# A change to a kernel

A Trainium2 kernel in raw Bass. Each change is traced through the code before it is run; then its result is given, and at the end why.

## The inputs

From the reference program:

~~~python
kernel_name = 'mk_xattn_ffn_d1_seqx_r4_9196b7'
~~~

The reference program's inputs, by name, type and shape:

~~~text
x: float32 [4, 512, 512]
ctx_1024: float32 [4, 512, 256]
L0_xattn_in_proj_w: float32 [512, 256]
L0_xattn_conv_w: float32 [512, 1, 4]
L0_xattn_conv_b: float32 [512]
L0_xattn_x_proj_w: float32 [48, 512]
L0_xattn_dt_proj_w: float32 [512, 16]
L0_xattn_dt_proj_b: float32 [512]
L0_xattn_A_log: float32 [512, 16]
L0_xattn_D: float32 [512]
L0_ffn_gate_w: float32 [16, 512]
L0_ffn_w_gate_up: float32 [16, 512, 704]
L0_ffn_w_down: float32 [16, 352, 512]
L0_ffn_shared_gate_up: float32 [512, 1408]
L0_ffn_shared_down: float32 [704, 512]
~~~

## The kernel

This version passes the check below. Parts that the changes do not touch are left out, as marked.

~~~python
import concourse.bass as bass
from concourse import mybir
from contextlib import ExitStack
F32 = mybir.dt.float32
I32 = mybir.dt.int32
U32 = mybir.dt.uint32
F32R = mybir.dt.float32r
ALU = mybir.AluOpType
ACT = mybir.ActivationFunctionType
AX = mybir.AxisListType
P = 128
B, L = 4, 512
DM, H = 256, 512
DT, NE = H // P, 16
NS, RK = 16, 16
NX = RK + 2 * NS
I = 352
IT = [(0, 128), (128, 128), (256, 96)]
KH = H // P
T = B * L
NT = T // P
TB = L // P
K = 2
UNITS = T * K // P + NE - 1
# ... lines 25 to 27 left out
GRP = 4
NG = NS // GRP
STEPS = DT * NS
RING_H, RING_G = 3, 8
# ... lines 32 to 48 left out
def sums_before(i, n):
    full = DT - 1
    slots = i * NS if not paired(i) else full * NS + (i - full) * (NS - len(PAIRED))
    return slots + n - sum(first_of_pair(i, m) for m in range(n))
def program(nc, x, ctxT, inT, convw, convb, xpT, dtT, dtb, alog, dskip, gateT, wgu, wdn, sgu, sdn, out):
    bc_d = nc.dram_tensor("bc_scratch", [B, 2 * NS, L], F32, kind="Internal").ap()
    u_d = nc.dram_tensor("u_scratch", [B, P, DT, L], F32, kind="Internal").ap()
    dt_d = nc.dram_tensor("dt_scratch", [B, P, DT, L], F32, kind="Internal").ap()
    sz_d = nc.dram_tensor("silu_z_scratch", [T, H], F32, kind="Internal").ap()
    x1_d = nc.dram_tensor("x1_scratch", [T, H], F32, kind="Internal").ap()
    xn_d = nc.dram_tensor("xn_scratch", [T + SPARE, H], F32, kind="Internal").ap()
    def batch_rows(t, b):
        return t[bass.ds(b * L, L), :].rearrange("(t p) h -> p t h", p=P)
    with ExitStack() as stack:
        def sb(name, shape, dt=F32):
            return stack.enter_context(nc.sbuf_tensor(name, shape, dt))
        def sem(name):
            return stack.enter_context(nc.semaphore(name))
        bank = [stack.enter_context(nc.psum_tensor(f"bank{i}", [P, 512], F32)) for i in range(8)]
        XIN, XDB, DTP = bank[0:2], bank[2], bank[4:8]
        HS, Y, GU, YO, TP = bank[0:3], bank[3], bank[4:6], bank[6], bank[7]
        G, U = GU
# ... lines 71 to 81 left out
        c_alog = sb("c_alog", [P, DT, NS])
        c_a = sb("c_a", [P, DT, NS])
        c_d = sb("c_d", [P, DT])
        c_gate = sb("c_gate", [P, KH, NE])
        ws_gu = sb("ws_gu", [P, KH, 4 * I])
        ws_dn = sb("ws_dn", [P, 2, 3, H])
        logits = sb("logits", [P, NT + 1, NE])
        halves = sb("halves", [P, TB])
        pre = ExitStack()
        def psb(name, shape, dt=F32):
            return pre.enter_context(nc.sbuf_tensor(name, shape, dt))
        p_ctx = psb("p_ctx", [P, 2, L])
        p_in = psb("p_in", [P, 2, H])
        p_xp = psb("p_xp", [P, DT, NX])
        p_dtw = psb("p_dtw", [RK, H])
        p_acc = psb("p_acc", [P, DT, L])
        p_u = psb("p_u", [P, DT, L])
        p_xd = psb("p_xd", [NX, L])
        p_abs = psb("p_abs", [P, 2, L])
        p_e = psb("p_e", [P, DT, L])
        p_relu = psb("p_relu", [P, DT, L])
        p_ln = psb("p_ln", [P, DT, L])
        p_ser = psb("p_ser", [P, DT, L])
        p_mask = psb("p_mask", [P, DT, L], I32)
        p_dt = psb("p_dt", [P, DT, L])
        p_x = psb("p_x", [P, TB, H])
        p_sz = psb("p_sz", [P, TB, H])
        p_st = psb("p_st", [P, TB, 6])
        p_mv = psb("p_mv", [P, TB, 2])
        p_ve = psb("p_ve", [P, TB])
        p_rs = psb("p_rs", [P, TB])
        p_nm = psb("p_nm", [P, TB])
        pre.close()
        scan = ExitStack()
# ... lines 116 to 123 stand in the diff
        e_y = sb("e_y", [P, 2, H])
# ... lines 125 to 131 stand in the diff
        f_ve = sb("f_ve", [P, TB])
        f_rs = sb("f_rs", [P, TB])
        f_nm = sb("f_nm", [P, TB])
        f_xn = sb("f_xn", [P, 2, H])
        f_xnT = sb("f_xnT", [P, TB, H])
        f_sg = sb("f_sg", [P, 2, I])
        f_h = sb("f_h", [P, 2, I])
        f_hT = sb("f_hT", [P, 2, 3, P])
        slots = ExitStack()
        def msb(name, shape, dt=F32):
            return slots.enter_context(nc.sbuf_tensor(name, shape, dt))
        m_u = msb("m_u", [P, 2, L])
        m_dt = msb("m_dt", [P, 2, L])
        m_w = msb("m_w", [P, 1, L])
        m_x = msb("m_x", [P, 2, TB, P])
        m_sz = msb("m_sz", [P, 2, L])
        m_y = msb("m_y", [P, L])
        slots.close()
        r_mx = sb("r_mx", [P, NT])
        r_e = sb("r_e", [P, NT, NE])
        r_sum = sb("r_sum", [P, NT])
        r_inv = sb("r_inv", [P, NT])
        r_s = sb("r_s", [P, NT, NE])
        r_top = sb("r_top", [P, NT, 8])
        r_ix = sb("r_ix", [P, NT, 8], U32)
        r_ixf = sb("r_ixf", [P, NT, K])
        r_m = sb("r_m", [P, K, NT, NE])
        r_ms = sb("r_ms", [P, NT, NE])
        r_tot = sb("r_tot", [P, NE, NT])
        r_res = sb("r_res", [P, NE, NT])
        r_inc = sb("r_inc", [P, NE, NT])
        r_cmp = sb("r_cmp", [P, NE, NT])
        r_nt = sb("r_nt", [P, NE])
        r_end = sb("r_end", [P, NE])
        r_base = sb("r_base", [P, NE])
        r_pos = sb("r_pos", [P, NT, NE])
        r_mp = sb("r_mp", [P, K, NT, NE])
        r_p = sb("r_p", [P, K, NT])
        r_pi = sb("r_pi", [P, K, NT], I32)
        r_qi = sb("r_qi", [P, K, NT], I32)
        r_ri = sb("r_ri", [P, K, NT], I32)
        r_q = sb("r_q", [P, K, NT])
        r_r = sb("r_r", [P, K, NT])
        r_tok = sb("r_tok", [P, K, NT])
        r_w = sb("r_w", [P, K, NT])
        t_exp = sb("t_exp", [P, UNITS + 1])
        t_expi = sb("t_expi", [P, UNITS + 1], I32)
        t_end = sb("t_end", [P, NE], I32)
        t_tok = sb("t_tok", [P, UNITS + 2], I32)
        t_w = sb("t_w", [P, UNITS + 1])
        e_sg = sb("e_sg", [P, I])
        e_h = sb("e_h", [P, 3 * P])
        beyond = sb("beyond", [P, BEYOND])
        both = ExitStack()
        bcs = both.enter_context(nc.sbuf_tensor("bcs", [P, 2, NS, L], F32))
        Bs, Cs = bcs[:, 0], bcs[:, 1]
        both.close()
        flat = dbu[:, :, :].rearrange("p n l -> p (n l)")
        r_ohr = flat[:, 0:K * NT * P].rearrange("p (c j) -> p c j", j=P)
        o = K * NT * P
        r_rhs = flat[:, o:o + K * NT * 2 * UNITS].rearrange("p (c v u) -> p c v u", v=2, u=UNITS)
        r_ohq = gs[:, :, :].rearrange("p n l -> p (n l)")[:, 0:K * NT * UNITS].rearrange("p (c u) -> p c u", u=UNITS)
# ... lines 194 to 204 stand in the diff
            z_var z_rstd z_norm sz_ready sz_stored a_exp a_ready pool_step tap_done zstat_done soft_done dummy_ready
            u0_loaded u1_loaded d0_loaded d1_loaded x0_loaded x1_loaded s0_loaded s1_loaded
            b0_loaded b1_loaded b2_loaded b3_loaded c0_loaded c1_loaded c2_loaded c3_loaded
            w_ready dbu_ready exp_done scan_done g_ready pair_ready ymm_done y_taken yT_ready x1_ready x1_stored
# ... lines 209 to 215 stand in the diff
        (const_loaded, weights_loaded, ctx_loaded, z_loaded, consts_made, tables_made,
         xin_ready, acc_ready, conv_done, u_ready, u_stored, xd_ready, xd_copied, bc_stored,
         dtp_ready, dtp_free, abs_done, e_ready, ln_ready, ser_ready, dt_ready, dt_stored,
         z_var, z_rstd, z_norm, sz_ready, sz_stored, a_exp, a_ready, pool_step, tap_done, zstat_done, soft_done,
         dummy_ready) = [s[n] for n in names[:34]]
        u_loaded = [s["u0_loaded"], s["u1_loaded"]]
        d_loaded = [s["d0_loaded"], s["d1_loaded"]]
        x_loaded = [s["x0_loaded"], s["x1_loaded"]]
        s_loaded = [s["s0_loaded"], s["s1_loaded"]]
        b_loaded = [s[f"b{q}_loaded"] for q in range(NG)]
        c_loaded = [s[f"c{q}_loaded"] for q in range(NG)]
        at = names.index("w_ready")
        (w_ready, dbu_ready, exp_done, scan_done, g_ready, pair_ready, ymm_done, y_taken, yT_ready, x1_ready, x1_stored,
         xt0_loaded, xt1_loaded, xt2_loaded, xt3_loaded, var_ready, rstd_ready, norm_ready, xn_ready, xn0_stored, xn1_stored, xnT_ready, xnT_copied, lg_ready,
         lg_copied, gate_ready, up_ready, sg_ready, h_ready, hT_ready, hT_copied, down_ready, down_added,
         out_stored, trash_stored, rt_max, rt_exp, rt_mask, rt_rank, rt_oh, rt_table,
# ... lines 232 to 239 stand in the diff
        (ex_ready, exT_copied, eg_ready, eu_ready, esg_ready, eh_ready, ehT_ready, ehT_copied,
         ey_ready, ey_taken, scattered, gated_done, tstat_done, route_step, idx_step, waits_passed) = [s[n] for n in names[at:at + 16]]
        block = stack.enter_context(nc.Block())
        def held(eng):
            eng.sem_inc(waits_passed)
        def from_one(eng, count):
            eng.sem_inc(count, 1)
        def pre_finished(eng):
            for stored in (u_stored, bc_stored, dt_stored, sz_stored):
                eng.wait_ge(stored, 1 + 16 * B)
        @block.sync
        def _(sp):
            for count in (u_stored, sz_stored, bc_stored, dt_stored, out_stored, xn0_stored, xn1_stored):
                from_one(sp, count)
            for dst, src in ((p_in[:], inT.rearrange("(t p) n -> p t n", p=P)), (c_conv[:], convw), (c_convb[:], convb),
                             (p_xp[:], xpT.rearrange("(t p) n -> p t n", p=P)), (p_dtw[:], dtT), (c_dtb[:], dtb),
                             (c_alog[:], alog), (c_d[:], dskip), (c_gate[:], gateT.rearrange("(t p) n -> p t n", p=P))):
                sp.dma_start(dst, src).then_inc(const_loaded, 16)
            def load_ctx(b):
                sp.dma_start(p_ctx[:], ctxT[bass.ds(b, 1)].rearrange("a (t p) l -> p (a t) l", p=P)).then_inc(ctx_loaded, 16)
            def load_x(b):
                sp.dma_start(p_x[:], batch_rows(x, b)).then_inc(z_loaded, 16)
            def dt_store(b):
                sp.wait_ge(dt_ready, 1 + b * DT + DT)
                sp.dma_start(dt_d[bass.ds(b, 1)].rearrange("a p t l -> p (a t) l"), p_dt[:]).then_inc(dt_stored, 16)
            def step(b, last=False):
# ... lines 266 to 269 left out
                sp.dma_start(u_d[bass.ds(b, 1)].rearrange("a p t l -> p (a t) l"), p_u[:]).then_inc(u_stored, 16)
# ... lines 271 to 275 left out
                sp.dma_start(bc_d[bass.ds(b, 1)].rearrange("a n l -> (a n) l"), p_xd[RK:NX, :]).then_inc(bc_stored, 16)
            def load_bc(b, g, which):
                dst, row, done = ((Bs, 0, b_loaded), (Cs, NS, c_loaded))[which]
                src = bc_d[bass.ds(b, 1), row + g * GRP:row + (g + 1) * GRP, :].rearrange("a n l -> a (n l)")
                sp.dma_start(dst[:, g * GRP:(g + 1) * GRP, :].rearrange("p n l -> p (n l)"),
                             src.to_broadcast([P, GRP * L])).then_inc(done[g], 16)
# ... lines 282 to 284 left out
            for c in range(2):
                for t, (r, n) in enumerate(IT):
                    sp.dma_start(ws_dn[0:n, c, t, :], sdn[c * I + r:c * I + r + n, :]).then_inc(weights_loaded, 16)
# ... lines 288 to 291 left out
            with sp.Fori(1, B - 1) as b:
# ... lines 293 to 299 left out
            def load_dtu(b, q):
                par = q % 2
                sp.dma_start(m_dt[:, par, :], dt_d[bass.ds(b, 1), :, q, :].rearrange("a p l -> p (a l)")).then_inc(d_loaded[par], 16)
                sp.dma_start(m_u[:, par, :], u_d[bass.ds(b, 1), :, q, :].rearrange("a p l -> p (a l)")).then_inc(u_loaded[par], 16)
            def load_xsz(b, q):
                par = q % 2
                sp.dma_start(m_x[:, par], batch_rows(x, b)[:, :, q * P:(q + 1) * P]).then_inc(x_loaded[par], 16)
                sp.dma_start(m_sz[:, par], sz_d[bass.ds(b * L + q * P, P), :]).then_inc(s_loaded[par], 16)
# ... lines 308 to 315 left out
            def x1_store(b, q, i):
                sp.wait_ge(x1_ready, i + 1)
                held(sp)
                sp.dma_start(batch_rows(x1_d, b)[:, :, q * P:(q + 1) * P], m_x[:, q % 2]).then_inc(x1_stored, 16)
            def xt_load(j, jb):
                sp.wait_ge(x1_stored, jb * 16 * DT + 16 * DT)
                sp.dma_start(xt[:, j[1], :], x1_d[bass.ds(j[0] * P, P), :]).then_inc(xt_loaded[j[1]], 16)
            def xn_store(j):
                sp.wait_ge(xn_ready, j[0] + 1)
                sp.dma_start(xn_d[bass.ds(j[0] * P + SPARE, P), :], f_xn[:, j[1] % 2, :]).then_inc(xn_stored[j[1] % 2], 16)
            def out_store(f):
                sp.wait_ge(down_added, 1 + f[0] + 1)
                sp.dma_start(out[bass.ds(f[0] * P, P), :], xt[:, (f[1] + 2) % 4, :]).then_inc(out_stored, 16)
            def slot(b, q, rows, last=False):
# ... lines 330 to 335 left out
                if more:
                    sp.wait_ge(y_taken, i)
                    held(sp)
# ... lines 339 to 345 left out
                if more:
                    sp.wait_ge(x1_stored, i * 16)
                    held(sp)
                    load_xsz(nb, nq)
                if rows:
                    sp.wait_ge(out_stored, 1 + j[0] * 16)
                    held(sp)
                    if q == 0:
                        xt_load(j, b - 1)
                    if q < TB - 1:
                        xt_load((j[0] + 1, q + 1), b - 1)
                if new_bc:
                    for g in range(NG):
                        sp.wait_ge(g_ready, i * NS + g * GRP + GRP)
                        load_bc(b + 1, g, 1)
                        if rows and g == 2:
                            out_store(j)
                            xn_store(j)
                elif rows:
                    out_store(j)
                    xn_store(j)
            for q in range(DT):
                slot(0, q, False)
            with sp.Fori(1, B - 1) as b:
                for q in range(DT):
                    slot(b, q, True)
            for q in range(DT):
# ... lines 373 to 381 stand in the diff
            for q in range(2):
                xt_load((first + q, q), B - 1)
            out_store((first, 0))
            sp.wait_ge(out_stored, 1 + (first + 1) * 16)
            xt_load((first + 2, 2), B - 1)
            xn_store((first, 0))
            out_store((first + 1, 1))
            sp.wait_ge(out_stored, 1 + (first + 2) * 16)
# ... lines 390 to 411 stand in the diff
        @block.tensor
        def _(pe):
            mm = nc.tensor.matmul
            for count in (xin_ready, xnT_ready, hT_ready, down_ready, eu_ready, ey_ready):
                from_one(pe, count)
            pe.wait_ge(const_loaded, 16 * 9)
            pe.wait_ge(consts_made, 6)
            def project(b):
                pe.wait_ge(ctx_loaded, b * 16 + 16)
                for q in range(DT):
                    pe.wait_ge(conv_done, b * DT + q + 1)
                    for t in range(2):
                        last = mm(XIN[q % 2][:], p_in[:, t, q * P:(q + 1) * P], p_ctx[:, t, :], start=t == 0, stop=t == 1)
                    last.then_inc(xin_ready, 1)
                pe.wait_ge(xd_copied, 1 + b)
                for q in range(DT):
                    pe.wait_ge(u_ready, b * DT + q + 1)
                    last = mm(XDB[0:NX, :], p_xp[:, q, :], p_u[:, q, :], start=q == 0, stop=q == DT - 1)
                last.then_inc(xd_ready, 1)
                pe.wait_ge(xd_copied, 1 + b + 1)
                for q in range(DT):
                    if not isinstance(b, int):
                        pe.wait_ge(dtp_free, (b - 1) * DT + q + 1)
                    mm(DTP[q][:], p_dtw[:, q * P:(q + 1) * P], p_xd[0:RK, :], start=True, stop=True).then_inc(dtp_ready, 1)
            project(0)
            with pe.Fori(1, B) as b:
# ... lines 438 to 441 left out
            def y_sum(b, q, n):
                i, k = b * DT + q, q * NS + n
# ... lines 444 to 449 left out
                else:
                    pe.wait_ge(g_ready, i * NS + n + 1)
                mm(Y[:], ident[:], gs[:, k % RING_G, :], start=n == 0, stop=n == NS - 1).then_inc(ymm_done, 1)
# ... lines 453 to 459 left out
            def xn_turn(j, x1_count):
# ... lines 461 to 463 left out
                for t in range(KH):
                    last = nc.tensor.transpose(TP[:, t * P:(t + 1) * P], f_xn[:, j[1] % 2, t * P:(t + 1) * P], ident[:])
                last.then_inc(xnT_ready, 1)
            def router(f, copied):
                pe.wait_ge(xnT_copied, 1 + copied)
                pe.wait_ge(lg_copied, 1 + f[0])
                for t in range(KH):
                    last = mm(TP[:, 0:NE], f_xnT[:, (f[1] + 3) % 4, t * P:(t + 1) * P], c_gate[:, t, :], start=t == 0, stop=t == KH - 1)
                last.then_inc(lg_ready, 1)
            def shared(f):
                at = (f[1] + 2) % 4
                lhs = [f_xnT[:, at, t * P:(t + 1) * P] for t in range(KH)]
                def rows_in(c, half):
                    dst, off, done = GU[c], half * 2 * I + c * I, (gate_ready, up_ready)[half]
                    def piece(ts):
                        if ts[0] == 0 and half == 0:
# ... lines 480 to 483 left out
                        elif ts[0] == 0:
                            pe.wait_ge(sg_ready, 2 * f[0] + c + 1)
                        for t in ts:
                            last = mm(dst[:, 0:I], lhs[t], ws_gu[:, t, off:off + I], start=t == 0, stop=t == KH - 1)
                        if ts[-1] == KH - 1:
                            last.then_inc(done, 1)
                    return [lambda: piece([0, 1]), lambda: piece([2, 3])]
                def turn(c):
                    pe.wait_ge(h_ready, 1 + 2 * f[0] + c + 1)
                    for t, (r, n) in enumerate(IT):
                        last = nc.tensor.transpose(GU[c][0:n, t * P:(t + 1) * P], f_h[:, c, r:r + n], ident[:])
                    last.then_inc(hT_ready, 1)
                def down(c, t):
# ... lines 497 to 500 left out
                    n = IT[t][1]
                    last = mm(YO[:], f_hT[0:n, c, t, :], ws_dn[0:n, c, t, :], start=c == 0 and t == 0, stop=c == 1 and t == 2)
# ... lines 503 to 506 left out
            def slot(b, q, rows):
# ... lines 508 to 518 left out
                for n in range(NS):
# ... lines 520 to 528 left out
            with pe.Fori(1, B) as b:
# ... lines 530 to 550 left out
            mm(RANK[:, 0:NT * NE], upper[:], ms, start=True, stop=True).then_inc(rt_rank, 1)
            mm(TOT[:, 0:NT * NE], ones[:], ms, start=True, stop=True).then_inc(rt_rank, 1)
            whole((NT, 0))
            for c in range(K * NT):
                if c % 8 == 0:
                    pe.wait_ge(rt_oh, c // 8 + 1)
                last = mm(TABLE[:, 0:2 * UNITS], r_ohr[:, c, :], r_rhs[:, c, :, :].rearrange("p v u -> p (v u)"),
                          start=c == 0, stop=c == K * NT - 1)
            last.then_inc(rt_table, 1)
            def x_turn(k, par, loads):
                pe.wait_ge(gx_loaded[par], loads)
                pe.wait_ge(exT_copied, k)
                for t in range(KH):
                    last = nc.tensor.transpose(TX[:, t * P:(t + 1) * P], e_x[:, par, t * P:(t + 1) * P], ident[:])
                last.then_inc(ex_ready, 1)
            def expert_of(k):
                e = pe.value_load(t_expi[0:1, bass.ds(k, 1)], min_val=0, max_val=NE - 1)
                return e, e % 2
            def in_parts(dst, lhs, rhs, first, final):
                (a_hi, a_lo), (w_hi, w_lo) = lhs, rhs
                mm(dst, a_hi, w_hi, start=first, stop=False)
                mm(dst, a_hi, w_lo, start=False, stop=False)
                return mm(dst, a_lo, w_hi, start=False, stop=final)
            def up(k, par, half, e, ring):
                if half == 0:
                    pe.wait_ge(xT_split, k + 1)
                    pe.wait_ge(gu_split, e + 1)
                dst, done, free = ((G, eg_ready, esg_ready), (U, eu_ready, eu_taken))[half]
                pe.wait_ge(free, k)
                for t in range(KH):
                    w = [a[:, bass.ds(ring, 1), t, half * I:(half + 1) * I].rearrange("p a n -> p (a n)") for a in (e_gu_hi, e_gu_lo)]
                    rows = [a[:, par, t * P:(t + 1) * P] for a in (e_xT_hi, e_xT_lo)]
                    last = in_parts(dst[:, 0:I], rows, w, t == 0, t == KH - 1)
                last.then_inc(done, 1)
            def h_turn(k):
                pe.wait_ge(eh_ready, k + 1)
                pe.wait_ge(ehT_copied, k)
                for t in range(3):
# ... lines 589 to 601 stand in the diff
                piece()
            x_turn(0, 0, 16)
            for piece in rest[SPLIT - 2:]:
                piece()
            pe.wait_ge(hT_copied, 1 + 2 * (NT + 2))
            pe.wait_ge(h_ready, 1 + 2 * (NT + 2))
            pe.wait_ge(down_added, 1 + NT + 2)
            pe.wait_ge(tables_ready, 1)
            def step(k, par, loads):
                static = isinstance(k, int)
                if not static or k > 1:
                    before = expert_of(k - 2)
                now = expert_of(k)
                if not static or k < UNITS - 1:
                    x_turn(k + 1, 1 - par, loads)
                up(k, par, 0, *now)
                if not static or k > 1:
                    down(k - 2, *before)
                if not static or k:
                    h_turn(k - 1)
                up(k, par, 1, *now)
            step(0, 0, 16)
            step(1, 1, 32)
            with pe.Fori(1, UNITS // 2) as r:
                for half in range(2):
                    step(r * 2 + half, half, (r + half) * 16 + 16)
# ... lines 628 to 632 left out
        def _(act):
# ... lines 634 to 641 left out
            def silus(b):
# ... lines 643 to 652 left out
                f(p_xd[:], XDB[0:NX, :], ACT.Copy).then_inc(xd_copied, 1)
# ... lines 654 to 668 left out
            with act.Fori(1, B) as b:
# ... lines 670 to 678 left out
            def decay(b, q, n):
                k = q * NS + n
# ... lines 681 to 685 left out
            def gate(fx, c):
                act.wait_ge(gate_ready, 2 * fx[0] + c + 1)
                act.wait_ge(h_ready, 1 + 2 * fx[0])
                f(f_sg[:, c, :], GU[c][:, 0:I], ACT.Silu).then_inc(sg_ready, 1)
            def hT_copy(fx, c):
                act.wait_ge(hT_ready, 1 + 2 * fx[0] + c + 1)
                act.wait_ge(down_ready, 1 + fx[0])
                f(f_hT[:, c, 0:2, :], GU[c][:, 0:2 * P].rearrange("p (t j) -> p t j", t=2), ACT.Copy)
                f(f_hT[0:96, c, 2, :], GU[c][0:96, 2 * P:3 * P], ACT.Copy).then_inc(hT_copied, 1)
# ... lines 695 to 699 left out
            def xnT_copy(j, past):
                act.wait_ge(xnT_ready, 1 + j[0] + 1)
                act.wait_ge(down_ready, 1 + past)
                f(f_xnT[:, j[1], :], TP[:], ACT.Copy).then_inc(xnT_copied, 1)
            def slot(b, q, rows):
                j = ((b - 1) * DT + q, q)
                for n in range(NS):
# ... lines 707 to 723 left out
            with act.Fori(1, B) as b:
# ... lines 725 to 743 left out
            xn_of(2)
            xnT_of(2)
            xn_of(3)
            whole((first + 2, 2))
            xnT_of(3)
            act.wait_ge(rt_max, 1)
            f(r_e[:], r_e[:], ACT.Exp).then_inc(rt_exp, 1)
            whole((first + 3, 3))
            whole((NT, 0))
            gate((NT + 1, 1), 0)
            gate((NT + 1, 1), 1)
            def x_copy(k, par):
                act.wait_ge(ex_ready, k + 1)
                if k:
                    act.wait_ge(xT_split, k)
                if k > 1:
                    act.wait_ge(eu_ready, 1 + k - 1)
                f(e_xT[:], TX[:], ACT.Copy)
                f(e_xT_hi[:, par, :], TX[:], ACT.Copy).then_inc(exT_copied, 1)
            def gate_of(k):
                act.wait_ge(eg_ready, k + 1)
                if k:
                    act.wait_ge(eh_ready, k)
                f(e_sg[:], G[:, 0:I], ACT.Silu).then_inc(esg_ready, 1)
            def up_of(k):
                act.wait_ge(eu_ready, 1 + k + 1)
# ... lines 770 to 781 stand in the diff
                    act.wait_ge(scattered, (k - 1) * 16)
                f(e_y[:, par, :], YO[:], ACT.Identity, scale=t_w[:, k:k + 1], bias=zero[:]).then_inc(ey_taken, 1)
            def step(k, par):
                if k < UNITS - 1:
                    x_copy(k + 1, 1 - par)
                gate_of(k)
                if k > 1:
                    weigh(k - 2, par)
                if k:
                    h_copy(k - 1)
                up_of(k)
            act.wait_ge(tables_ready, 1)
            x_copy(0, 0)
            hT_copy((NT + 1, 1), 0)
            hT_copy((NT + 1, 1), 1)
            for k in range(UNITS):
                step(k, k % 2)
            weigh(UNITS - 2, 1)
            h_copy(UNITS - 1)
            weigh(UNITS - 1, 0)
        @block.gpsimd
        def _(pool):
            g = nc.gpsimd
            g.memset(ident[:], 0.0).then_inc(pool_step, 1)
            g.memset(ones[:], 1.0).then_inc(consts_made, 1)
            g.memset(halves[:], -0.5).then_inc(consts_made, 1)
# ... lines 808 to 821 left out
            def series(b):
                for q in range(DT):
                    pool.wait_ge(e_ready, b * DT + q + 1)
                    held(pool)
# ... lines 826 to 829 left out
            with pool.Fori(1, B) as b:
# ... lines 831 to 834 left out
            def slot(b, q, rows):
# ... lines 836 to 842 left out
                for gr in range(NG):
# ... lines 844 to 846 left out
                    if not (isinstance(b, int) and i == 0):
                        pool.wait_ge(scan_done, (i - 1) * NS + gr * GRP + GRP)
                    part_ = dbu[:, gr * GRP:(gr + 1) * GRP, :]
                    w = m_w[:, 0:1, :].to_broadcast([P, GRP, L])
# ... lines 851 to 855 left out
            def pair(i, q, gr):
                n = gr * GRP + GRP - 1
                k = q * NS + n
                pool.wait_ge(g_ready, i * NS + n + 1)
                first, second = gs[:, (k - 1) % RING_G, :], gs[:, k % RING_G, :]
# ... lines 861 to 864 left out
            for q in range(DT):
                slot(0, q, False)
            with pool.Fori(1, B) as b:
                for q in range(DT):
                    slot(b, q, True)
            for gr in PAIRED:
                pair(B * DT - 1, DT - 1, gr)
            for q in range(TB):
                rstd((NT - TB + q, q))
            pool.wait_ge(tables_ready, 1)
            for par in range(2):
                pool.wait_ge(xn_stored[par], 1 + 16 * (NT // 2))
            pool.wait_ge(trash_stored, 16 * (SPARE // P))
            def gather(k):
                par = k % 2
                if k > 1:
                    pool.wait_ge(ex_ready, k - 1)
                    pool.wait_ge(gx_loaded[par], k // 2 * 16)
                pool.indirect_dma_start(e_x[:, par, :], None, xn_d, bass.IndirectOffsetOnAxis(ap=t_tok[:, k:k + 1], axis=0)).then_inc(gx_loaded[par], 16)
            def split_rows(k):
                par = k % 2
                pool.wait_ge(exT_copied, k + 1)
                g.tensor_tensor(e_xT_lo[:, par, :], e_xT[:], e_xT_hi[:, par, :].bitcast(F32), ALU.subtract).then_inc(xT_split, 1)
            def hidden_of(k):
                pool.wait_ge(esg_ready, k + 1)
                pool.wait_ge(eu_taken, k + 1)
# ... lines 891 to 899 stand in the diff
                pool.wait_ge(ey_taken, 1 + k + 1)
                pool.indirect_dma_start(out, bass.IndirectOffsetOnAxis(ap=t_tok[:, k:k + 1], axis=0), e_y[:, k % 2, :], None,
                                        compute_op=ALU.add).then_inc(scattered, 16)
            gather(0)
            gather(1)
            g.memset(e_h[:, I:3 * P], 0.0)
            split_rows(0)
            gather(2)
            pool.wait_ge(out_stored, 1 + 16 * (NT + 2))
            for k in range(UNITS):
                if k < UNITS - 1:
# ... lines 911 to 923 stand in the diff
        def _(dve):
            v = nc.vector
            for count in (dt_ready, h_ready, down_added, lg_copied, ey_taken):
                from_one(dve, count)
            dve.wait_ge(const_loaded, 16 * 9)
            dve.wait_ge(a_exp, 1)
            v.tensor_scalar(c_a[:], c_a[:], -1.0, None, ALU.mult).then_inc(a_ready, 1)
            dve.sem_inc(conv_done, 2)
            def z_stats(b):
                dve.wait_ge(z_loaded, b * 16 + 16)
                for t in range(TB):
                    last = v.bn_stats(p_st[:, t, :], p_x[:, t, :])
                last.then_inc(zstat_done, 1)
                dve.wait_ge(zstat_done, b * 2 + 1)
                dve.wait_ge(sz_ready, 1 + b * TB)
                held(dve)
                for t in range(TB):
                    last = v.bn_aggr(p_mv[:, t, :], p_st[:, t, :])
                last.then_inc(zstat_done, 1)
                dve.wait_ge(zstat_done, b * 2 + 2)
                v.tensor_scalar(p_ve[:], p_mv[:, :, 0:2][:, :, 1], EPS, None, ALU.add).then_inc(z_var, 1)
            def z_shift(b):
                dve.wait_ge(z_rstd, b + 1)
                v.scalar_tensor_tensor(p_nm[:], p_mv[:, :, 0], -1.0, p_rs[:], ALU.mult, ALU.mult).then_inc(z_norm, 1)
            def taps(b, q):
                dve.wait_ge(acc_ready, b * DT + q + 1)
                for back in range(1, 4):
                    if back > 1:
                        dve.wait_ge(tap_done, (b * DT + q) * 2 + back - 1)
                    a = p_acc[:, q, back:L]
                    ins = v.scalar_tensor_tensor(a, XIN[q % 2][:, 0:L - back], c_conv[:, q, 3 - back:4 - back], a, ALU.mult, ALU.add)
# ... lines 955 to 959 left out
            def large(b):
                dve.wait_ge(dt_stored, 1 + b * 16)
                for q in range(DT):
                    dve.wait_ge(soft_done, b * 2 * DT + DT)
                    dve.wait_ge(ln_ready, b * DT + q + 1)
                    held(dve)
# ... lines 966 to 976 left out
            with dve.Fori(1, B) as b:
# ... lines 978 to 993 left out
            def scan(b, q, n):
                k = q * NS + n
# ... lines 996 to 1000 left out
            def times_c(b, q, n):
                k = q * NS + n
# ... lines 1003 to 1005 left out
                if not (isinstance(b, int) and b == 0 and k < RING_G):
                    i, m = (b * DT + q, n - RING_G) if n >= RING_G else (b * DT + q - 1, n - RING_G + NS)
                    dve.wait_ge(ymm_done, sums_before(i, m + 1) + first_of_pair(i, m))
                v.tensor_tensor(gs[:, k % RING_G, :], HS[k % RING_H][:], Cs[:, n, :], ALU.mult).then_inc(g_ready, 1)
            def take_y(b, i, q):
                dve.wait_ge(ymm_done, sums_before(i, NS))
# ... lines 1012 to 1020 left out
            def stats(j, jb):
# ... lines 1022 to 1025 left out
                held(dve)
# ... lines 1027 to 1033 left out
            def lg_copy(f):
                dve.wait_ge(lg_ready, f[0] + 1)
                v.tensor_copy(logits[:, bass.ds(f[0], 1), :].rearrange("p a e -> p (a e)"), TP[:, 0:NE]).then_inc(lg_copied, 1)
            def hidden(f, c):
# ... lines 1038 to 1040 left out
                v.tensor_tensor(f_h[:, c, :], f_sg[:, c, :], GU[c][:, 0:I], ALU.mult).then_inc(h_ready, 1)
            def add_shared(f):
                dve.wait_ge(down_ready, 1 + f[0] + 1)
                row = xt[:, (f[1] + 2) % 4, :]
                v.tensor_tensor(row, row, YO[:], ALU.add).then_inc(down_added, 1)
            def slot(b, q, rows):
# ... lines 1047 to 1049 left out
                for n in range(NS):
# ... lines 1051 to 1072 left out
                times_c(b, q, NS - 1)
            for q in range(DT):
                slot(0, q, False)
            with dve.Fori(1, B) as b:
# ... lines 1077 to 1097 left out
            done = [0]
            def link(ins):
                done[0] += 1
                ins.then_inc(route_step, 1)
                dve.wait_ge(route_step, done[0])
            dve.wait_ge(lg_copied, 1 + NT + 1)
            lg = logits[:, 1:NT + 1, :]
            by_tile = [P, NT, NE]
            link(v.reduce_max(r_mx[:], lg, AX.X))
            v.tensor_tensor(r_e[:], lg, r_mx[:].unsqueeze(2).to_broadcast(by_tile), ALU.subtract).then_inc(rt_max, 1)
# ... lines 1108 to 1118 left out
            for c in range(K):
                v.tensor_copy(r_w[:, c, :], r_top[:, :, c])
                last = v.tensor_tensor(r_m[:, c], iota_row[:, 0:NE].unsqueeze(1).to_broadcast(by_tile),
# ... lines 1122 to 1127 left out
            link(v.tensor_copy(r_tot[:], TOT[:, 0:NT * NE].rearrange("p (t e) -> p e t", e=NE)))
# ... lines 1129 to 1132 left out
            link(v.tensor_tensor(r_cmp[:], r_inc[:, :, NT - 1:NT].to_broadcast([P, NE, NT]),
                                 r_nt[:].unsqueeze(1).to_broadcast([P, NE, NT]), ALU.is_gt))
            link(v.reduce_sum(r_nt[:], r_cmp[:], AX.X))
            link(v.tensor_scalar(r_nt[:], r_nt[:], 1.0, None, ALU.max))
            link(v.tensor_tensor_scan(r_end[:], ones[:, 0:NE], r_nt[:], 0.0, ALU.mult, ALU.add))
            v.tensor_tensor(r_te, iota_row[:, 0:UNITS].unsqueeze(2).to_broadcast([P, UNITS, NE]),
                            r_end[:].unsqueeze(1).to_broadcast([P, UNITS, NE]), ALU.is_ge)
            link(v.tensor_tensor(r_base[:], r_end[:], r_nt[:], ALU.subtract))
            link(v.tensor_scalar(r_base[:], r_base[:], float(P), None, ALU.mult))
            v.reduce_sum(t_exp[:, 0:UNITS], r_te, AX.X)
            link(v.tensor_tensor(r_inc[:], r_inc[:], r_tot[:], ALU.subtract))
            link(v.tensor_tensor(r_inc[:], r_inc[:], r_base[:].unsqueeze(2).to_broadcast([P, NE, NT]), ALU.add))
            v.tensor_copy(t_end[:], r_end[:])
            link(v.tensor_scalar(t_expi[:, 0:UNITS], t_exp[:, 0:UNITS], float(NE - 1), None, ALU.min))
            link(v.tensor_tensor(r_pos[:], RANK[:, 0:NT * NE].rearrange("p (t e) -> p t e", e=NE),
                                 r_inc[:, :, :].rearrange("p e t -> p t e"), ALU.add))
            for c in range(K):
                last = v.tensor_tensor(r_mp[:, c], r_m[:, c], r_pos[:], ALU.mult)
            link(last)
            link(v.reduce_sum(r_p[:], r_mp[:], AX.X))
            hidden((NT, 0), 0)
            link(v.tensor_copy(r_pi[:], r_p[:]))
            v.tensor_single_scalar(r_qi[:], r_pi[:], 7, ALU.logical_shift_right)
            link(v.tensor_single_scalar(r_ri[:], r_pi[:], P - 1, ALU.bitwise_and))
            v.tensor_copy(r_q[:], r_qi[:])
            link(v.tensor_copy(r_r[:], r_ri[:]))
            link(v.tensor_scalar(r_tok[:, 0, :], iota_row[:, 0:NT], float(P), float(SPARE), ALU.mult, ALU.add))
            link(v.tensor_scalar(r_tok[:, 1, :], r_tok[:, 0, :], part[:], None, ALU.add))
            link(v.tensor_copy(r_tok[:, 0, :], r_tok[:, 1, :]))
            link(v.tensor_tensor(r_tok[:], r_tok[:], r_r[:], ALU.subtract))
            hidden((NT, 0), 1)
            cs = K * NT
            col = lambda a: a[:, :, :].rearrange("p c t -> p (c t)").unsqueeze(2)
            link(v.tensor_tensor(r_ohq, iota_row[:, 0:UNITS].unsqueeze(1).to_broadcast([P, cs, UNITS]),
                                 col(r_q).to_broadcast([P, cs, UNITS]), ALU.is_equal))
            v.tensor_tensor(r_rhs[:, :, 0, :], r_ohq, col(r_tok).to_broadcast([P, cs, UNITS]), ALU.mult)
            link(v.tensor_tensor(r_rhs[:, :, 1, :], r_ohq, col(r_w).to_broadcast([P, cs, UNITS]), ALU.mult))
            for c in range(0, cs, 8):
                v.tensor_tensor(r_ohr[:, c:c + 8, :], iota_row[:].unsqueeze(1).to_broadcast([P, 8, P]),
                                col(r_r)[:, c:c + 8, :].to_broadcast([P, 8, P]), ALU.is_equal).then_inc(rt_oh, 1)
            add_shared((NT, 0))
            dve.wait_ge(rt_table, 1)
# ... lines 1175 to 1202 stand in the diff
           L0_ffn_shared_gate_up, L0_ffn_shared_down):
    import numpy as np
    import concourse.bacc as bacc
    from concourse.bass_utils import run_bass_kernel_spmd as run
    def by_channel(a):
        a = np.asarray(a)
        return a.reshape(DT, P, -1).transpose(1, 0, 2)
    data = {
        "x": np.asarray(x).reshape(T, H), "ctxT": np.asarray(ctx_1024).transpose(0, 2, 1),
        "inT": np.asarray(L0_xattn_in_proj_w).T, "convw": by_channel(L0_xattn_conv_w),
        "convb": by_channel(L0_xattn_conv_b)[:, :, 0], "xpT": np.asarray(L0_xattn_x_proj_w).T,
        "dtT": np.asarray(L0_xattn_dt_proj_w).T, "dtb": by_channel(L0_xattn_dt_proj_b)[:, :, 0],
        "alog": by_channel(L0_xattn_A_log), "dskip": by_channel(L0_xattn_D)[:, :, 0],
        "gateT": np.asarray(L0_ffn_gate_w).T, "wgu": np.asarray(L0_ffn_w_gate_up), "wdn": np.asarray(L0_ffn_w_down),
        "sgu": np.asarray(L0_ffn_shared_gate_up), "sdn": np.asarray(L0_ffn_shared_down),
    }
    nc = bacc.Bacc("TRN2", target_bir_lowering=False, num_devices=1)
    arrays, args = {}, []
    for name in _INS:
        arrays[f"in_{name}"] = np.ascontiguousarray(data[name])
        args.append(nc.dram_tensor(f"in_{name}", list(data[name].shape), F32, kind="ExternalInput").ap())
    out = nc.dram_tensor("out_rows", [T + SPARE, H], F32, kind="ExternalOutput").ap()
    program(nc, *args, out)
    r = run(nc, [arrays], core_ids=[0])
    return r.results[0]["out_rows"][SPARE:].reshape(B, L, H)
~~~

## The check

Each version is built for the chip and then run in the instruction-level simulator with its race detector on. The run must end, and the outputs must be finite and agree with the reference within bounds. A version can fail by a data race, a semaphore race, a deadlock, NaN or inf, wrong values, a read of memory that it has not written, or a refusal by the build. The simulator fills memory that was never written with NaN and refuses most reads of bytes that still belong to an earlier tile.

## Change 1, to the kernel above

~~~diff
--- before.py
+++ after.py
@@ -116,8 +116,7 @@
         dbu = scan.enter_context(nc.sbuf_tensor("dbu", [P, NS, L], F32))
         gs = scan.enter_context(nc.sbuf_tensor("gs", [P, RING_G, L], F32))
         scan.close()
-        e_dn_hi = sb("e_dn_hi", [P, 2, 3, H], F32R)
-        e_dn_lo = sb("e_dn_lo", [P, 2, 3, H], F32R)
+        e_dn = sb("e_dn", [P, 2, 3, H])
         e_xT_hi = sb("e_xT_hi", [P, 2, H], F32R)
         e_xT_lo = sb("e_xT_lo", [P, 2, H], F32R)
         e_x = sb("e_x", [P, 2, H])
@@ -125,7 +124,7 @@
         e_xT = sb("e_xT", [P, H])
         e_hT = sb("e_hT", [P, 3, P])
         e_u = sb("e_u", [P, I])
-        sb("e_end", [P, (NS + RING_G) * L - 4 * 3 * H - 9 * H - 3 * P - I])
+        sb("e_end", [P, (NS + RING_G) * L - 2 * 3 * H - 9 * H - 3 * P - I])
         xt = sb("xt", [P, TB, H])
         f_st = sb("f_st", [P, TB, 6])
         f_mv = sb("f_mv", [P, TB, 2])
@@ -194,11 +193,8 @@
         o += K * NT * 2 * UNITS
         r_te = flat[:, o:o + UNITS * NE].rearrange("p (u e) -> p u e", e=NE)
         e_gu = sb("e_gu", [P, KH, 2 * I])
-        e_dn = sb("e_dn", [P, 3, H])
         e_gu_hi = sb("e_gu_hi", [P, 2, KH, 2 * I], F32R)
         e_gu_lo = sb("e_gu_lo", [P, 2, KH, 2 * I], F32R)
-        e_hT_hi = sb("e_hT_hi", [P, 3, P], F32R)
-        e_hT_lo = sb("e_hT_lo", [P, 3, P], F32R)
         names = """const_loaded weights_loaded ctx_loaded z_loaded consts_made tables_made
             xin_ready acc_ready conv_done u_ready u_stored xd_ready xd_copied bc_stored
             dtp_ready dtp_free abs_done e_ready ln_ready ser_ready dt_ready dt_stored
@@ -209,7 +205,7 @@
             xt0_loaded xt1_loaded xt2_loaded xt3_loaded var_ready rstd_ready norm_ready xn_ready xn0_stored xn1_stored xnT_ready xnT_copied lg_ready lg_copied
             gate_ready up_ready sg_ready h_ready hT_ready hT_copied down_ready down_added out_stored
             trash_stored rt_max rt_exp rt_mask rt_rank rt_oh rt_table tables_ready
-            gu_loaded gu_split dn_loaded dn_split split_step xT_split e_taken hT_split gidx_ready w_copied
+            gu_loaded gu_split dn_loaded dn_free split_step xT_split e_taken gidx_ready w_copied
             gx0_loaded gx1_loaded ex_ready exT_copied eg_ready eu_ready esg_ready eh_ready ehT_ready ehT_copied
             ey_ready ey_taken scattered gated_done tstat_done route_step idx_step waits_passed""".split()
         s = {n: sem(n) for n in names}
@@ -232,8 +228,8 @@
          tables_ready) = [s[n] for n in names[at:at + 42]]
         xt_loaded = [xt0_loaded, xt1_loaded, xt2_loaded, xt3_loaded]
         xn_stored = [xn0_stored, xn1_stored]
-        gu_loaded, gu_split, dn_loaded, dn_split = s["gu_loaded"], s["gu_split"], s["dn_loaded"], s["dn_split"]
-        split_step, xT_split, eu_taken, hT_split = s["split_step"], s["xT_split"], s["e_taken"], s["hT_split"]
+        gu_loaded, gu_split, dn_loaded, dn_free = s["gu_loaded"], s["gu_split"], s["dn_loaded"], s["dn_free"]
+        split_step, xT_split, eu_taken = s["split_step"], s["xT_split"], s["e_taken"]
         gx_loaded = [s["gx0_loaded"], s["gx1_loaded"]]
         (gidx_ready, w_copied) = s["gidx_ready"], s["w_copied"]
         at = names.index("ex_ready")
@@ -373,9 +369,9 @@
                 slot(B - 1, q, True, last=True)
             def load_gu(e):
                 sp.dma_start(e_gu[:], wgu[bass.ds(e, 1)].rearrange("a (t p) n -> p (a t) n", p=P)).then_inc(gu_loaded, 16)
-            def load_dn(e):
-                sp.dma_start(e_dn[:, 0:2, :], wdn[bass.ds(e, 1), 0:2 * P, :].rearrange("a (t p) n -> p (a t) n", p=P)).then_inc(dn_loaded, 16)
-                sp.dma_start(e_dn[0:IT[2][1], 2, :], wdn[bass.ds(e, 1), 2 * P:I, :].rearrange("a p n -> (a p) n")).then_inc(dn_loaded, 16)
+            def load_dn(e, ring):
+                sp.dma_start(e_dn[:, ring, 0:2, :], wdn[bass.ds(e, 1), 0:2 * P, :].rearrange("a (t p) n -> p (a t) n", p=P)).then_inc(dn_loaded, 16)
+                sp.dma_start(e_dn[0:IT[2][1], ring, 2, :], wdn[bass.ds(e, 1), 2 * P:I, :].rearrange("a p n -> (a p) n")).then_inc(dn_loaded, 16)
             x1_store(B - 1, DT - 1, B * DT - 1)
             first = NT - TB
             sp.wait_ge(out_stored, 1 + first * 16)
@@ -390,22 +386,26 @@
             xt_load((NT - 1, TB - 1), B - 1)
             sp.wait_ge(g_ready, B * STEPS)
             load_gu(0)
-            load_dn(0)
             for q in range(1, TB):
                 xn_store((first + q, q))
             for f in range(first + 2, NT + 1):
                 out_store((f, f % TB))
-            def next_expert(e):
+            def next_gu(e):
                 sp.wait_ge(gu_split, e)
                 held(sp)
                 load_gu(e)
-                sp.wait_ge(dn_split, e)
-                held(sp)
-                load_dn(e)
-            next_expert(1)
+            sp.wait_ge(rt_table, 1)
+            load_dn(0, 0)
+            load_dn(1, 1)
+            next_gu(1)
             out_store((NT + 1, 1))
-            with sp.Fori(2, NE) as e:
-                next_expert(e)
+            with sp.Fori(1, NE // 2) as r:
+                for ring in range(2):
+                    e = r * 2 + ring
+                    next_gu(e)
+                    sp.wait_ge(dn_free, e - 1)
+                    held(sp)
+                    load_dn(e, ring)
             sp.wait_ge(scattered, 16 * UNITS)
             sp.wait_ge(out_stored, 1 + 16 * (NT + 2))
             sp.wait_ge(trash_stored, 16 * (SPARE // P))
@@ -589,13 +589,13 @@
                     last = nc.tensor.transpose(TH[:, t * P:(t + 1) * P], e_h[:, t * P:(t + 1) * P], ident[:])
                 last.then_inc(ehT_ready, 1)
             def down(k, e, ring):
-                pe.wait_ge(hT_split, k + 1)
-                pe.wait_ge(dn_split, e + 1)
+                pe.wait_ge(ehT_copied, k + 1)
+                pe.wait_ge(dn_loaded, e * 32 + 32)
                 pe.wait_ge(ey_taken, 1 + k)
                 for t in range(3):
                     n = IT[t][1]
-                    w = [a[0:n, bass.ds(ring, 1), t, :].rearrange("p a n -> p (a n)") for a in (e_dn_hi, e_dn_lo)]
-                    last = in_parts(YO[:], [a[0:n, t, :] for a in (e_hT_hi, e_hT_lo)], w, t == 0, t == 2)
+                    w = e_dn[0:n, bass.ds(ring, 1), t, :].rearrange("p a n -> p (a n)")
+                    last = mm(YO[:], e_hT[0:n, t, :], w, start=t == 0, stop=t == 2)
                 last.then_inc(ey_ready, 1)
             rest = shared((NT + 1, 1))
             for piece in rest[:SPLIT - 2]:
@@ -770,12 +770,9 @@
                 f(e_u[:], U[:, 0:I], ACT.Copy).then_inc(eu_taken, 1)
             def h_copy(k):
                 act.wait_ge(ehT_ready, k + 1)
-                if k:
-                    act.wait_ge(hT_split, k)
                 act.wait_ge(ey_ready, 1 + k)
                 src = TH[:, 0:3 * P].rearrange("p (t j) -> p t j", j=P)
-                f(e_hT[:], src, ACT.Copy)
-                f(e_hT_hi[:], src, ACT.Copy).then_inc(ehT_copied, 1)
+                f(e_hT[:], src, ACT.Copy).then_inc(ehT_copied, 1)
             def weigh(k, par):
                 act.wait_ge(ey_ready, 1 + k + 1)
                 if k > 1:
@@ -891,9 +888,6 @@
                 if k:
                     pool.wait_ge(ehT_ready, k)
                 g.tensor_tensor(e_h[:, 0:I], e_sg[:], e_u[:], ALU.mult).then_inc(eh_ready, 1)
-            def split_hidden(k):
-                pool.wait_ge(ehT_copied, k + 1)
-                g.tensor_tensor(e_hT_lo[:], e_hT[:], e_hT_hi[:].bitcast(F32), ALU.subtract).then_inc(hT_split, 1)
             def scatter(k):
                 if k:
                     pool.wait_ge(scattered, k * 16)
@@ -911,13 +905,10 @@
                     split_rows(k + 1)
                 if k + 3 < UNITS:
                     gather(k + 3)
-                if k:
-                    split_hidden(k - 1)
                 hidden_of(k)
                 if k > 1:
                     scatter(k - 2)
             scatter(UNITS - 2)
-            split_hidden(UNITS - 1)
             scatter(UNITS - 1)
             pool.wait_ge(scattered, 16 * UNITS)
         @block.vector
@@ -1175,28 +1166,24 @@
             v.tensor_copy(t_w[:, 0:UNITS], TABLE[:, UNITS:2 * UNITS])
             link(v.tensor_scalar(t_tok[:, 0:UNITS], TABLE[:, 0:UNITS], part[:], None, ALU.add))
             v.tensor_copy(t_w[:, UNITS:UNITS + 1], part[:]).then_inc(tables_ready, 1)
-            def split(e, ring, end):
-                for raw, hi, lo, loaded, used, done, pieces in (
-                        (e_gu, e_gu_hi, e_gu_lo, (gu_loaded, 16), eu_ready, gu_split, ((P, slice(0, KH)),)),
-                        (e_dn, e_dn_hi, e_dn_lo, (dn_loaded, 32), ey_ready, dn_split, ((P, slice(0, 2)), (IT[2][1], slice(2, 3))))):
-                    dve.wait_ge(loaded[0], (e + 1) * loaded[1])
-                    if end is not None:
-                        dve.wait_ge(used, 1 + end)
-                    for n, ts in pieces:
-                        last = v.tensor_copy(hi[0:n, ring, ts, :], raw[0:n, ts, :])
-                    last.then_inc(split_step, 1)
-                    dve.wait_ge(split_step, 2 * e + (1 if raw is e_gu else 2))
-                    for n, ts in pieces:
-                        last = v.tensor_tensor(lo[0:n, ring, ts, :], raw[0:n, ts, :], hi[0:n, ring, ts, :].bitcast(F32), ALU.subtract)
-                    last.then_inc(done, 1)
-            split(0, 0, None)
+            def split(e, ring, end, used):
+                dve.wait_ge(gu_loaded, (e + 1) * 16)
+                if end is not None:
+                    dve.wait_ge(eu_ready, 1 + end)
+                v.tensor_copy(e_gu_hi[:, ring], e_gu[:]).then_inc(split_step, 1)
+                dve.wait_ge(split_step, e + 1)
+                v.tensor_tensor(e_gu_lo[:, ring], e_gu[:], e_gu_hi[:, ring].bitcast(F32), ALU.subtract).then_inc(gu_split, 1)
+                if used is not None:
+                    dve.wait_ge(ey_ready, 1 + used)
+                    dve.sem_inc(dn_free, 1)
+            split(0, 0, None, None)
             whole((NT + 1, 1))
-            split(1, 1, None)
+            split(1, 1, None, None)
             with dve.Fori(1, NE // 2) as r:
                 for ring in range(2):
                     e = r * 2 + ring
                     end = dve.value_load(t_end[0:1, bass.ds(e - 2, 1)], min_val=0, max_val=UNITS)
-                    split(e, ring, end)
+                    split(e, ring, end, end)
 _INS = ["x", "ctxT", "inT", "convw", "convb", "xpT", "dtT", "dtb", "alog", "dskip", "gateT", "wgu", "wdn", "sgu", "sdn"]
 def kernel(x, ctx_1024, L0_xattn_in_proj_w, L0_xattn_conv_w, L0_xattn_conv_b, L0_xattn_x_proj_w, L0_xattn_dt_proj_w,
            L0_xattn_dt_proj_b, L0_xattn_A_log, L0_xattn_D, L0_ffn_gate_w, L0_ffn_w_gate_up, L0_ffn_w_down,
~~~

### Trace

1. The hunks, in order.
- `e_dn_hi`, `e_dn_lo` (F32R, `[P, 2, 3, H]`) become one F32 `e_dn` of that shape, in the region that shares bytes with `dbu` and `gs`.
- `e_end` pads by `2 * 3 * H` less, in step with that removal.
- The separate `e_dn`, `e_hT_hi` and `e_hT_lo` go.
- Semaphores: `dn_split` becomes `dn_free`; `hT_split` goes.
- SP: `load_dn(e, ring)` writes `e_dn[:, ring]`; loads 0 and 1 follow `rt_table`; loads 2 to 15 follow `dn_free`.
- PE `down`: one fp32 product per piece into `YO`, with waits `ehT_copied`, `dn_loaded`, `ey_taken`.
- ACT `h_copy`: one copy into `e_hT`.
- Pool: `split_hidden` goes.
- DVE `split`: only `e_gu` is split; after `ey_ready` it increments `dn_free`.

2. Layout, in fp32 elements per partition from the start of `dbu`, with H=512, P=128, I=352. `e_dn` takes 0..3072, `e_xT_hi` ..4096, `e_xT_lo` ..5120, `e_x` ..6144, `e_y` ..7168, `e_xT` ..7680, `e_hT` ..8064, `e_u` ..8416. The pad fills to 12288. UNITS is 2048*2/128+15 = 47. The routing overlays are `r_ohr` 0..4096, `r_rhs` 4096..7104, `r_te` 7104..7856 and `r_ohq` 8192..9696. Total space does not grow, so no sum is needed.

3. Does a moved buffer overwrite routing data still in use? `e_dn` lies on `r_ohr`, which the TABLE matmuls read; SP waits `rt_table` first, and that comes from the last of them. `e_x` lies on `r_rhs`; `gather(0)` waits `tables_ready`, and DVE issues that after `dve.wait_ge(rt_table, 1)`. `e_xT`, `e_hT` and `e_u` touch `r_te` and `r_ohq`; ACT writes them after `act.wait_ge(tables_ready, 1)`, and the DVE reads feed linked steps before that. All of these are ordered.

4. Can SP hang at `rt_table`? The preceding `out_store` up to NT needs `down_added` from `add_shared((NT, 0))`, which DVE runs before its own `rt_table` wait. The TABLE matmuls need only `rt_oh` from DVE. `load_gu(0)` is already issued, so `split(0, ...)` can run later. No cycle here.

5. Can the expert loop hang? Take expert 1 with one unit, k=end0, so unit end0+1 belongs to expert 2. `up(end0+1, half 0)` needs `gu_split` ≥ 3. For e=2, SP issues `load_gu(2)` before it waits `dn_free`; DVE needs `eu_ready` ≥ 1+end0, met in step end0-1, and increments `gu_split` before waiting `ey_ready`. Then `down(end0-1)` runs in step end0+1 and frees DVE, giving `dn_free`=1, and SP issues `load_dn(2, 0)`. For e=3 the same shift by one unit holds. At e=15 the wait is `dn_free` ≥ 14, and `split(2)` to `split(15)` supply 14. The counts close.

6. Is a ring half overwritten too early? `load_dn(e, ring)` waits for `dn_free` ≥ e-1. DVE posts it after `ey_ready` ≥ 1+t_end[e-2], the last `down` on expert e-2. Since `down` calls run in unit order, the half is no longer read. The WAR direction is closed by `dve.wait_ge(ey_ready, 1 + used)`.

7. The removed waits on the hidden path. `hT_split` used to hold ACT until Pool had read `e_hT`; Pool no longer reads it. PE reads `e_hT` in `down(k-1)`, and `h_copy(k)` waits `ey_ready` ≥ 1+k, which `down(k-1)` supplies after the initial 1. `down(k)` waits `ehT_copied` ≥ k+1, set by the one remaining copy. The ragged third piece reads partitions 0:96 of both operands, and both are written there. Plain fp32 operands already serve `ws_dn`. This path is closed.

8. The read direction on `e_dn`. The old PE wait was on `dn_split`, an in-order DVE count, and SP could not issue load e+1 until `dn_split` reached e+1, after `dn_loaded` had reached that load's total. So only one expert's pair was ever in flight on `dn_loaded`. What orders them now?

SP issues `load_dn(0, 0)` and `load_dn(1, 1)` back to back. Each is two DMAs of 16 on the one semaphore, so four DMAs totalling 64 are in flight. PE's first `down(0, ...)` waits `dn_loaded` ≥ 0*32+32 = 32.

9. Can 32 be reached without both DMAs of expert 0? The Trainium skill, on DMA, states that a DMA's 16 is made of separate engine completions, and that with two DMAs in flight on one semaphore a later one's early completions can fill the count of an earlier one. Issuing both from SP does not order them. For instance 16 from the first DMA, 10 from the second and 6 from expert 1's first make 32 with part of expert 0's third block missing. Nothing on SP, PE or DVE stands between load 0's completion and load 1's issue; `next_gu(1)` follows, and it waits for `gu_split`.

10. Do later trips repeat it? `load_dn(2, 0)` waits `dn_free` ≥ 1, meaning expert 0 is done; it has no wait of its own on `dn_loaded`. Load 1's wait is 64, and PE may not yet have reached it when load 2 adds increments. Load 3 against load 2 is the same: it waits `dn_free` ≥ 2, not `dn_loaded`. So the wait `e * 32 + 32`, taken by its count alone, is ambiguous at the first use.

11. Comparison inside the kernel: overlapping streams there are split by slot, such as `xt0_loaded` to `xt3_loaded`, `gx0_loaded`/`gx1_loaded` and `xn0_stored`/`xn1_stored`. `const_loaded` takes nine DMAs, but is waited at the full 16*9. `dn_loaded` is now waited at a partial sum instead.

12. Weighing: layout, hangs, ring reuse and the hidden path close. The open fault is `pe.wait_ge(dn_loaded, e * 32 + 32)` with up to two experts' loads in flight on one semaphore. The two initial loads are unordered on every schedule. The forecast is a semaphore race reported at the first `down`.

Verdict before the run: it fails with a semaphore race (chance of passing: 8 in 100).

### Result

The version passed the check. It also gave the right result on a Trainium2 chip.

## Why change 1 passed

A near version read memory that it had not written, or went out of bounds:

~~~text
RuntimeError: Attempt to read data for sbuf tensor e_dn (id: 46) accessed memory that's potentially conflicting with
  - dbu (line 116, 
~~~

From that version to this one:

~~~diff
--- before.py
+++ after.py
@@ -387,5 +387,4 @@
             sp.wait_ge(g_ready, B * STEPS)
             load_gu(0)
-            load_dn(0, 0)
             for q in range(1, TB):
                 xn_store((first + q, q))
@@ -396,6 +395,8 @@
                 held(sp)
                 load_gu(e)
+            sp.wait_ge(rt_table, 1)
+            load_dn(0, 0)
+            load_dn(1, 1)
             next_gu(1)
-            load_dn(1, 1)
             out_store((NT + 1, 1))
             with sp.Fori(1, NE // 2) as r:
~~~

`e_dn` now takes elements 0 to 3072 of the region it shares with `dbu`, and `r_ohr` is a view of `dbu` over elements 0 to 4096. Both ring halves therefore lie on routing data. DVE writes `r_ohr` and PE reads it in the TABLE matmuls, whose last one increments `rt_table`. The line that keeps the loads clear is `sp.wait_ge(rt_table, 1)`, placed before `load_dn(0, 0)` and `load_dn(1, 1)`. The Trainium skill on the tensor engine says matmuls complete in program order, so that last increment covers the earlier reads.

The near version issued `load_dn(0, 0)` right after `load_gu(0)`, with `g_ready` as the last wait before it and no wait on `rt_table`. Routing then wrote `dbu` bytes over the loaded weights. The message is a refused read of `e_dn`, conflicting with `dbu`; the writer is likely the `r_ohr` one-hot build and the reader `down`. The near version's `load_dn(1, 1)` already stood behind `next_gu(1)`, hence behind `split(0, ...)`, which DVE runs after its own `rt_table` wait. The early load of expert 0 was the exposed one.

The rule is the check's: it refuses most reads of bytes that still belong to an earlier tile. The version also gave the right result on a chip.

The trace in hindsight. Step 12 went wrong, building on steps 8 to 10. It took `pe.wait_ge(dn_loaded, e * 32 + 32)` with two experts' loads in flight and turned the skill page's hardware hazard into a report "on every schedule". That the simulator's race detector counts partial DMA increments in this way was assumed; no printed line or message says so, and the run raised nothing.

The counting in step 9 agrees with the skill page: a later DMA's engine completions can fill an earlier one's count. The passing version still has that wait. Order is the likely reason that it did no harm: `down(0, ...)` comes only in PE's third step, after a wait on `xT_split` that Pool raises past 1 only behind `pool.wait_ge(out_stored, 1 + 16 * (NT + 2))`, and SP issues the last of those stores after both loads.

Step 3 did visit the place the near version broke and closed it with the right wait. The hang and ring steps recount correctly. Step 1 has the pad backwards: the amount subtracted falls from `4 * 3 * H` to `2 * 3 * H`, so `e_end` grows by `2 * 3 * H`; the total of 12288 in step 2 is right.

To carry over. When a weight buffer moves onto bytes that scratch views still use, check that its first load waits for the last reader of those views. Before forecasting a report from the hazard of a shared DMA semaphore, look for order that already stands between its DMAs and the wait.
